# A change to a kernel

A Trainium2 kernel in raw Bass. Each change is traced through the code before it is run; then its result is given, and at the end why.

## The inputs

From the reference program:

~~~python
kernel_name = 'mk_dlrm_tower_d1_rec_r8_8ade28'
~~~

The reference program's inputs, by name, type and shape:

~~~text
r_dense_x: float32 [2048, 128]
ids: int32 [2048, 26]
tbl_0: float32 [1000, 128]
tbl_1: float32 [1000, 128]
tbl_2: float32 [1250, 128]
tbl_3: float32 [12500, 128]
tbl_4: float32 [1000, 128]
tbl_5: float32 [12500, 128]
tbl_6: float32 [125000, 128]
tbl_7: float32 [12500, 128]
tbl_8: float32 [1000, 128]
tbl_9: float32 [1000, 128]
tbl_10: float32 [12500, 128]
tbl_11: float32 [12500, 128]
tbl_12: float32 [1250, 128]
tbl_13: float32 [1000, 128]
tbl_14: float32 [1250, 128]
tbl_15: float32 [1250, 128]
tbl_16: float32 [1250, 128]
tbl_17: float32 [1000, 128]
tbl_18: float32 [1250, 128]
tbl_19: float32 [12500, 128]
tbl_20: float32 [1250, 128]
tbl_21: float32 [1000, 128]
tbl_22: float32 [1250, 128]
tbl_23: float32 [1000, 128]
tbl_24: float32 [12500, 128]
tbl_25: float32 [1250, 128]
W_top1: float32 [479, 512]
b_top1: float32 [512]
W_top2: float32 [512, 256]
b_top2: float32 [256]
W_top3: float32 [256, 1]
~~~

## The kernel

This version passes the check below.

~~~python
from contextlib import ExitStack
import numpy as np
import concourse.bass as bass
from concourse import mybir
F32 = mybir.dt.float32
F32R = mybir.dt.float32r
F16 = mybir.dt.float16
I32 = mybir.dt.int32
ALU = mybir.AluOpType
ACT = mybir.ActivationFunctionType
P = 128
BATCH = 2048
DIM = 128
TABLES = 26
NF = TABLES + 1
QUARTERS = 4
TILES = 4
QCOLS = TILES * P
HID1, HID2 = 512, 256
ONE_HOT = [0, 1, 4, 8, 9, 13]
ONE_HOT_ROWS = 1000
GATHERED = [f for f in range(TABLES) if f not in ONE_HOT]
FEATURES = ONE_HOT + GATHERED + [TABLES]
NO = len(ONE_HOT)
NG = len(GATHERED)
SLOTS = NG + 1
CHUNKS = 8
CROWS = ONE_HOT_ROWS // CHUNKS
OH_BUFS = 3
SBLK = 4
GROUPS = P // SBLK
T_UNITS = [(a, min(8, SLOTS - a)) for a in range(0, SLOTS, 8)]
G_UNITS = 4
G_PER_UNIT = GROUPS // G_UNITS
UNITS = len(T_UNITS) + G_UNITS
HALF_G = 2 * GROUPS
NK = (NF - 1) // 2
ZCOLS = NF + NK
IROWS = 9
PCHUNK = IROWS * NK
PCHUNKS = NF // IROWS
MLP_USES = HID1 // P + HID2 // P + 1
SPREAD = (1, 2, 3)
PER_STEP = NO * CHUNKS // len(SPREAD)
FPAD = 32
def pair_rows():
    rows = []
    for i in range(NF):
        for k in range(1, NK + 1):
            a, b = sorted((FEATURES[i], FEATURES[(i + k) % NF]))
            rows.append(a * (NF - 1) - a * (a - 1) // 2 + b - a - 1)
    return np.array(rows + list(range(len(rows), len(rows) + DIM)))
def dlrm(nc, dense, ids, ids_rows, tables, w1, b1, w2, b2, w3, out):
    with ExitStack() as ctx:
        def sb(name, shape, dt=F32):
            return ctx.enter_context(nc.sbuf_tensor(name, shape, dt))
        def ps(name, shape):
            return ctx.enter_context(nc.psum_tensor(name, shape, F32))
        def sem(name):
            return ctx.enter_context(nc.semaphore(name))
        tab_hi = sb("tab_hi", [P, NO, CHUNKS, DIM], F32R)
        tab_lo = sb("tab_lo", [P, NO, CHUNKS, DIM], F32R)
        looked_up = sb("looked_up", [P, 2, NO, QCOLS])
        rows = sb("rows", [P, TILES, SLOTS, DIM])
        ct = sb("ct", [P, 2, GROUPS, SBLK, FPAD])
        z = sb("z", [P, 2, NF, HALF_G])
        pairs = sb("pairs", [PCHUNK, PCHUNKS, QCOLS])
        dense_t = sb("dense_t", [P, 2, QCOLS])
        h1 = sb("h1", [P, HID1 // P, QCOLS])
        h2 = sb("h2", [P, HID2 // P, QCOLS])
        w1_sb = sb("w1_sb", [P, PCHUNKS + 1, HID1])
        w2_sb = sb("w2_sb", [P, HID1 // P, HID2])
        w3_sb = sb("w3_sb", [P, HID2 // P])
        b1_sb = sb("b1_sb", [P, HID1 // P])
        b2_sb = sb("b2_sb", [P, HID2 // P])
        one_hot = sb("one_hot", [CROWS, OH_BUFS, QCOLS], F32R)
        small = sb("small", [33, BATCH // 2])
        ids16 = small[0:NO, :].bitcast(F16)
        y = small[32:33, 0:QCOLS]
        pick = sb("pick", [NO, NO, CROWS], F16)
        row_no_i = sb("row_no_i", [P, CHUNKS], I32)
        row_no = sb("row_no", [P, CHUNKS])
        ident = sb("ident", [P, P])
        idx = sb("idx", [P, TILES, TABLES], I32)
        raw = h1[:].rearrange("p m n -> p (m n)").rearrange("p (r n) -> p r n", r=2)
        ids_int = ct[0:NO, 0].rearrange("p g s f -> p (g s f)")[:, 0:BATCH].bitcast(I32)
        ring = [ps(f"ring{r}", [P, 2, 512]) for r in range(2)]
        spread_ids = ps("spread_ids", [P, 512])
        table_out = ps("table_out", [P, 512])
        mlp = [ps(f"mlp{r}", [P, 512]) for r in range(2)]
        z_dram = nc.dram_tensor("z_dram", [2, SBLK, 32, ZCOLS, HALF_G], F32, kind="Internal").ap()
        idx_loaded = [sem(f"idx_loaded{t}") for t in range(TILES)]
        dense_loaded = [sem(f"dense_loaded{t}") for t in range(TILES)]
        gathered = [sem(f"gathered{t}") for t in range(TILES)]
        ids_loaded = sem("ids_loaded")
        ids_converted = sem("ids_converted")
        raw_loaded = [sem(f"raw_loaded{r}") for r in range(2)]
        hi_made = sem("hi_made")
        lo_made = sem("lo_made")
        cleared = sem("cleared")
        consts_made = sem("consts_made")
        row_no_made = sem("row_no_made")
        padding_made = sem("padding_made")
        weights_loaded = sem("weights_loaded")
        ids_spread = sem("ids_spread")
        one_hot_made = sem("one_hot_made")
        one_hot_used = sem("one_hot_used")
        table_read = sem("table_read")
        placed = sem("placed")
        ring_filled = sem("ring_filled")
        ring_read_act = sem("ring_read_act")
        ring_read_dve = sem("ring_read_dve")
        z_stored = [sem(f"z_stored{h}") for h in range(2)]
        pairs_loaded = [sem(f"pairs_loaded{h}") for h in range(2)]
        mlp_filled = sem("mlp_filled")
        mlp_read = sem("mlp_read")
        y_stored = sem("y_stored")
        settled = sem("settled")
        block = ctx.enter_context(nc.Block())
        def settle(eng):
            eng.sem_inc(settled, 1)
        def rows_read(q, t):
            return UNITS * (q * TILES + t) + len(T_UNITS)
        def table_rows(f):
            return tables[f].rearrange("(p c) d -> p (c d)", c=CHUNKS)
        def gram_view(r, s):
            return ring[r][32 * s:32 * s + NF, :, 0:4 * SBLK * NF].rearrange(
                "p b (g s f) -> p b g s f", g=4, s=SBLK)[:, :, :, s, :]
        def z_view(t, gu, s):
            at = (t % 2) * GROUPS + gu * G_PER_UNIT
            return z[32 * s:32 * s + NF, t // 2, :, at:at + G_PER_UNIT].rearrange(
                "p f (b g) -> p b g f", b=2)
        @block.sync
        def _(sp):
            def load_idx(q, t):
                sp.dma_start(idx[:, t, :], ids[bass.ds((q * TILES + t) * P, P), :]).then_inc(idx_loaded[t], 16)
            def load_dense(q, t):
                sp.dma_start(rows[:, t, NG, :], dense[bass.ds((q * TILES + t) * P, P), :]).then_inc(
                    dense_loaded[t], 16)
            def load_next(q, t):
                sp.wait_ge(gathered[t], 16 * NG * (q + 1))
                settle(sp)
                load_idx(q + 1, t)
                sp.wait_ge(ring_filled, rows_read(q, t))
                settle(sp)
                load_dense(q + 1, t)
            def regroup(q, t):
                h = t // 2
                sp.wait_ge(ring_read_act, UNITS * (q * TILES + t + 1))
                settle(sp)
                sp.wait_ge(ring_read_dve, G_UNITS * (q * TILES + t + 1))
                settle(sp)
                sp.wait_ge(mlp_filled, MLP_USES * q + 1)
                settle(sp)
                dst = z_dram[h].rearrange("s i j g -> (s i) j g")
                sp.dma_start(dst[:, 0:NF, :], z[:, h, :, :]).then_inc(z_stored[h], 16)
                sp.dma_start(dst[:, NF:ZCOLS, :], z[:, h, 0:NK, :]).then_inc(z_stored[h], 16)
                sp.wait_ge(z_stored[h], 32 * (q + 2))
                settle(sp)
                for c in range(PCHUNKS):
                    for s in range(SBLK):
                        src = bass.AP(z_dram.tensor, z_dram[h, s, c * IROWS, c * IROWS + 1, 0:1].offset,
                                      [[(ZCOLS + 1) * HALF_G, IROWS], [HALF_G, NK], [1, HALF_G]])
                        at = (h * SBLK + s) * HALF_G
                        sp.dma_start(pairs[:, c, at:at + HALF_G], src).then_inc(pairs_loaded[h], 16)
            def store_y(q):
                sp.wait_ge(mlp_read, MLP_USES * (q + 1) + 1)
                settle(sp)
                for h in range(2):
                    n = QCOLS // 2
                    dst = out[bass.ds(q * QCOLS + h * n, n), :].rearrange(
                        "(t s g) o -> o s t g", t=2, s=SBLK)
                    sp.dma_start(dst, y[:, h * n:(h + 1) * n].rearrange(
                        "o (s t g) -> o s t g", s=SBLK, t=2)).then_inc(y_stored, 16)
            sp.sem_inc(y_stored, 32)
            for h in range(2):
                sp.sem_inc(z_stored[h], 32)
            load_idx(0, 0)
            sp.dma_start(ids_int, ids_rows).then_inc(ids_loaded, 16)
            for t in range(1, TILES):
                load_idx(0, t)
            for k, f in enumerate(ONE_HOT):
                if k == 2:
                    for t in range(TILES):
                        load_dense(0, t)
                if k >= 2:
                    sp.wait_ge(lo_made, k - 1)
                sp.dma_start(raw[0:CROWS, k % 2, :], table_rows(f)).then_inc(raw_loaded[k % 2], 16)
            for dst, src in (
                (w1_sb[0:PCHUNK, 0:PCHUNKS, :], w1[0:PCHUNK * PCHUNKS, :].rearrange("(c p) n -> p c n", p=PCHUNK)),
                (w1_sb[:, PCHUNKS, :], w1[PCHUNK * PCHUNKS:PCHUNK * PCHUNKS + DIM, :]),
                (w2_sb[:], w2.rearrange("(c p) n -> p c n", p=P)),
                (w3_sb[:], w3),
                (b1_sb[:], b1),
                (b2_sb[:], b2),
            ):
                sp.dma_start(dst, src).then_inc(weights_loaded, 16)
            sp.wait_ge(padding_made, 2)
            with sp.Fori(0, QUARTERS - 1) as q:
                for t in range(TILES):
                    load_next(q, t)
                    if t % 2:
                        regroup(q, t)
                store_y(q)
            for t in range(1, TILES, 2):
                regroup(QUARTERS - 1, t)
            store_y(QUARTERS - 1)
            sp.wait_ge(y_stored, 32 * (QUARTERS + 1))
        @block.gpsimd
        def _(pool):
            pool.memset(ident[:], 0.0).then_inc(cleared, 1)
            pool.memset(pick[:], 0.0).then_inc(cleared, 1)
            pool.iota(row_no_i[:], [[1, CHUNKS]], base=0, channel_multiplier=CHUNKS).then_inc(consts_made, 1)
            pool.wait_ge(cleared, 2)
            pool.affine_select(out=ident[:], in_=ident[:], compare_op=ALU.not_equal, fill=1.0, base=0,
                               pattern=[[-1, P]], channel_multiplier=1).then_inc(consts_made, 1)
            pool.affine_select(out=pick[:], in_=pick[:], compare_op=ALU.not_equal, fill=1.0, base=0,
                               pattern=[[-1, NO], [0, CROWS]], channel_multiplier=1).then_inc(consts_made, 1)
            def gather(t):
                for s, f in enumerate(GATHERED):
                    pool.indirect_dma_start(
                        rows[:, t, s, :], None, tables[f],
                        bass.IndirectOffsetOnAxis(ap=idx[:, t, f:f + 1], axis=0)).then_inc(gathered[t], 16)
            for t in range(TILES):
                pool.wait_ge(idx_loaded[t], 16)
                gather(t)
            with pool.Fori(1, QUARTERS) as q:
                for t in range(TILES):
                    pool.wait_ge(ring_filled, rows_read(q - 1, t))
                    pool.wait_ge(idx_loaded[t], 16 * (q + 1))
                    settle(pool)
                    gather(t)
        @block.tensor
        def _(pe):
            def spread(q, k):
                pe.wait_ge(one_hot_made, CHUNKS * (q * NO + k))
                settle(pe)
                pe.matmul(spread_ids[0:CROWS, :], pick[:, k, :], ids16[:, bass.ds(q * QCOLS, QCOLS)],
                          start=True, stop=True).then_inc(ids_spread, 1)
            def look_up(q, k, c):
                if c == CHUNKS - 2 and k + 1 < NO:
                    spread(q, k + 1)
                pe.wait_ge(one_hot_made, CHUNKS * (q * NO + k) + c + 1)
                if c == 0:
                    pe.wait_ge(table_read, q * NO + k)
                hot = one_hot[:, (k * CHUNKS + c) % OH_BUFS, :]
                pe.matmul(table_out[:], tab_hi[0:CROWS, k, c, :], hot, start=(c == 0), stop=False)
                pe.matmul(table_out[:], tab_lo[0:CROWS, k, c, :], hot, start=False,
                          stop=(c == CHUNKS - 1)).then_inc(one_hot_used, 1)
            def ring_free(q, t, u):
                w = UNITS * (q * TILES + t) + u
                if isinstance(w, int) and w < 2:
                    return
                pe.wait_ge(ring_read_act, w - 1)
                g = u - 2 - len(T_UNITS)
                if g >= 0:
                    pe.wait_ge(ring_read_dve, G_UNITS * (q * TILES + t) + g + 1)
                elif u < 2:
                    pe.wait_ge(ring_read_dve, G_UNITS * (q * TILES + t) + u - 1)
            def tile(q, t, chunks):
                if chunks and chunks[0] == 0:
                    spread(q + 1, 0)
                pe.wait_ge(gathered[t], 16 * NG * (q + 1))
                pe.wait_ge(dense_loaded[t], 16 * (q + 1))
                for u, (first, n) in enumerate(T_UNITS):
                    r = (UNITS * t + u) % 2
                    ring_free(q, t, u)
                    for i in range(n):
                        mm = pe.transpose(ring[r][:, i // 4, (i % 4) * P:(i % 4 + 1) * P],
                                          rows[:, t, first + i, :], ident[:])
                    mm.then_inc(ring_filled, 1)
                done = 0
                for gu in range(G_UNITS):
                    u = len(T_UNITS) + gu
                    r = (UNITS * t + u) % 2
                    if gu == 0:
                        pe.wait_ge(placed, q * TILES + t + 1)
                        pe.wait_ge(ring_read_act, UNITS * (q * TILES + t) + len(T_UNITS))
                    ring_free(q, t, u)
                    for i in range(G_PER_UNIT):
                        g = gu * G_PER_UNIT + i
                        left = ct[:, t % 2, g].rearrange("p s f -> p (s f)")
                        right = ct[:, t % 2, g, :, 0:NF]
                        n = SBLK * NF
                        mm = pe.matmul(ring[r][:, i // 4, (i % 4) * n:(i % 4 + 1) * n], left, right,
                                       start=True, stop=True)
                        if i == G_PER_UNIT - 1:
                            mm.then_inc(ring_filled, 1)
                        while chunks and done < (g + 1) * len(chunks) // GROUPS:
                            look_up(q + 1, *divmod(chunks[done], CHUNKS))
                            done += 1
            def mlp_layers(q):
                def bank(j):
                    pe.wait_ge(mlp_read, MLP_USES * q + max(j, 1))
                    return mlp[j % 2]
                n1, n2 = HID1 // P, HID2 // P
                for h in range(2):
                    pe.wait_ge(pairs_loaded[h], 16 * PCHUNKS * SBLK * (q + 1))
                for m in range(n1):
                    acc = bank(m)
                    cols = slice(m * P, (m + 1) * P)
                    for c in range(PCHUNKS):
                        pe.matmul(acc[:], w1_sb[0:PCHUNK, c, cols], pairs[:, c, :], start=(c == 0), stop=False)
                    pe.matmul(acc[:], w1_sb[:, PCHUNKS, cols], dense_t[:, q % 2, :],
                              start=False, stop=True).then_inc(mlp_filled, 1)
                for m in range(n2):
                    acc = bank(n1 + m)
                    pe.wait_ge(mlp_read, MLP_USES * q + n1 + 1)
                    for c in range(n1):
                        mm = pe.matmul(acc[:], w2_sb[:, c, m * P:(m + 1) * P], h1[:, c, :],
                                       start=(c == 0), stop=(c == n1 - 1))
                    mm.then_inc(mlp_filled, 1)
                acc = bank(n1 + n2)
                pe.wait_ge(mlp_read, MLP_USES * q + n1 + n2 + 1)
                for c in range(n2):
                    mm = pe.matmul(acc[0:1, :], w3_sb[:, c:c + 1], h2[:, c, :], start=(c == 0), stop=(c == n2 - 1))
                mm.then_inc(mlp_filled, 1)
            pe.sem_inc(mlp_filled, 1)
            pe.wait_ge(consts_made, 3)
            pe.wait_ge(ids_converted, 1)
            spread(0, 0)
            for k in range(NO):
                pe.wait_ge(lo_made, k + 1)
                for c in range(CHUNKS):
                    look_up(0, k, c)
            pe.wait_ge(padding_made, 2)
            tile(0, 0, [])
            pe.wait_ge(weights_loaded, 16 * 6)
            with pe.Fori(0, QUARTERS - 1) as q:
                for t in range(1, TILES):
                    tile(q, t, list(range(PER_STEP * (t - 1), PER_STEP * t)))
                tile(q + 1, 0, [])
                mlp_layers(q)
            for t in range(1, TILES):
                tile(QUARTERS - 1, t, [])
            mlp_layers(QUARTERS - 1)
        @block.scalar
        def _(act):
            def read_table(q, k):
                act.wait_ge(one_hot_used, CHUNKS * (q * NO + k + 1))
                settle(act)
                act.copy(looked_up[:, q % 2, k, :], table_out[:]).then_inc(table_read, 1)
            def tile(q, t, chunks):
                slot = ct[:, t % 2].rearrange("p g s f -> p f s g")
                act.wait_ge(table_read, NO * (q + 1))
                if not (isinstance(q, int) and q * TILES + t == 0):
                    act.wait_ge(ring_filled, rows_read(q, t - 1))
                settle(act)
                for k in range(NO):
                    cp = act.copy(slot[:, k], looked_up[:, q % 2, k, t * P:(t + 1) * P].rearrange(
                        "p (s g) -> p s g", s=SBLK))
                cp.then_inc(placed, 1)
                for u, (first, n) in enumerate(T_UNITS):
                    r = (UNITS * t + u) % 2
                    act.wait_ge(ring_filled, UNITS * (q * TILES + t) + u + 1)
                    settle(act)
                    src = ring[r][:].rearrange("p b n -> p (b n)")
                    if first + n == SLOTS:
                        d = dense_t[:, q % 2, :].rearrange("p (h s t g) -> p h s t g", h=2, s=SBLK, t=2)
                        act.copy(d[:, t // 2, :, t % 2, :],
                                 src[:, (n - 1) * P:n * P].rearrange("p (s g) -> p s g", s=SBLK))
                    act.copy(slot[:, NO + first:NO + first + n],
                             src[:, 0:n * P].rearrange("p (k s g) -> p k s g", k=n, s=SBLK)).then_inc(
                                 ring_read_act, 1)
                for gu in range(G_UNITS):
                    u = len(T_UNITS) + gu
                    act.wait_ge(ring_filled, UNITS * (q * TILES + t) + u + 1)
                    if gu == 0 and t % 2 == 0:
                        act.wait_ge(z_stored[t // 2], 32 * (q + 1))
                    act.copy(z_view(t, gu, 0), gram_view((UNITS * t + u) % 2, 0))
                    act.copy(z_view(t, gu, 1), gram_view((UNITS * t + u) % 2, 1)).then_inc(ring_read_act, 1)
                    if chunks and gu % 2:
                        read_table(q + 1, chunks[gu * PER_STEP // G_UNITS] // CHUNKS)
            def mlp_layers(q):
                n1, n2 = HID1 // P, HID2 // P
                for j in range(n1 + n2):
                    act.wait_ge(mlp_filled, MLP_USES * q + j + 2)
                    dst, bias = (h1[:, j, :], b1_sb[:, j:j + 1]) if j < n1 else (h2[:, j - n1, :],
                                                                                 b2_sb[:, j - n1:j - n1 + 1])
                    act.activation(dst, mlp[j % 2][:], ACT.Relu, bias=bias).then_inc(mlp_read, 1)
                act.wait_ge(mlp_filled, MLP_USES * (q + 1) + 1)
                act.wait_ge(y_stored, 32 * (q + 1))
                act.copy(y, mlp[(n1 + n2) % 2][0:1, :]).then_inc(mlp_read, 1)
            act.sem_inc(mlp_read, 1)
            for k in range(NO):
                act.wait_ge(raw_loaded[k % 2], 16 * (k // 2 + 1))
                act.copy(tab_hi[0:CROWS, k].rearrange("p c d -> p (c d)"), raw[0:CROWS, k % 2, :]).then_inc(
                    hi_made, 1)
                if k >= 1:
                    read_table(0, k - 1)
            read_table(0, NO - 1)
            act.wait_ge(padding_made, 2)
            tile(0, 0, [])
            act.wait_ge(weights_loaded, 16 * 6)
            with act.Fori(0, QUARTERS - 1) as q:
                for t in range(1, TILES):
                    tile(q, t, list(range(PER_STEP * (t - 1), PER_STEP * t)))
                tile(q + 1, 0, [])
                mlp_layers(q)
            for t in range(1, TILES):
                tile(QUARTERS - 1, t, [])
            mlp_layers(QUARTERS - 1)
        @block.vector
        def _(dve):
            def compare(q, k, c):
                if c == 0:
                    dve.wait_ge(ids_spread, q * NO + k + 1)
                if not (isinstance(q, int) and q * NO + k == 0 and c < OH_BUFS):
                    dve.wait_ge(one_hot_used, CHUNKS * (q * NO + k) + c - OH_BUFS + 1)
                dve.tensor_scalar(one_hot[:, (k * CHUNKS + c) % OH_BUFS, :], spread_ids[0:CROWS, :], row_no[0:CROWS, c:c + 1],
                                  None, ALU.is_equal).then_inc(one_hot_made, 1)
            def read_unit(q, t, gu):
                u = len(T_UNITS) + gu
                dve.wait_ge(ring_filled, UNITS * (q * TILES + t) + u + 1)
                if gu == 0 and t % 2 == 0:
                    dve.wait_ge(z_stored[t // 2], 32 * (q + 1))
                dve.tensor_copy(z_view(t, gu, 2), gram_view((UNITS * t + u) % 2, 2))
                dve.tensor_copy(z_view(t, gu, 3), gram_view((UNITS * t + u) % 2, 3)).then_inc(ring_read_dve, 1)
            def tile(q, t, chunks):
                per = len(chunks) // G_UNITS
                for n, chunk in enumerate(chunks):
                    compare(q + 1, *divmod(chunk, CHUNKS))
                    gu = (n - per - 2) // per
                    if n == per * (gu + 1) + 2 and 0 <= gu < G_UNITS - 1:
                        read_unit(q, t, gu)
                for gu in range(G_UNITS - 1 if chunks else 0, G_UNITS):
                    read_unit(q, t, gu)
            dve.wait_ge(consts_made, 3)
            dve.tensor_copy(row_no[:], row_no_i[:]).then_inc(row_no_made, 1)
            dve.wait_ge(ids_loaded, 16)
            dve.tensor_copy(ids16, ids_int).then_inc(ids_converted, 1)
            dve.wait_ge(row_no_made, 1)
            for k in range(NO):
                dve.wait_ge(hi_made, k + 1)
                dve.tensor_tensor(tab_lo[0:CROWS, k].rearrange("p c d -> p (c d)"), raw[0:CROWS, k % 2, :],
                                  tab_hi[0:CROWS, k].rearrange("p c d -> p (c d)").bitcast(F32),
                                  ALU.subtract).then_inc(lo_made, 1)
                for c in range(CHUNKS):
                    compare(0, k, c)
                if k == 0:
                    dve.memset(z[:], 0.0).then_inc(padding_made, 1)
                    dve.memset(ct[:, :, :, :, NF:FPAD], 0.0).then_inc(padding_made, 1)
            dve.wait_ge(padding_made, 2)
            tile(0, 0, [])
            with dve.Fori(0, QUARTERS - 1) as q:
                for t in range(1, TILES):
                    tile(q, t, list(range(PER_STEP * (t - 1), PER_STEP * t)))
                tile(q + 1, 0, [])
            for t in range(1, TILES):
                tile(QUARTERS - 1, t, [])
def kernel(**inputs):
    import concourse.bacc as bacc
    from concourse.bass_utils import run_bass_kernel_spmd
    nc = bacc.Bacc("TRN2", target_bir_lowering=False, num_devices=1)
    ids = np.asarray(inputs["ids"])
    arrays = {name: np.asarray(inputs[name]) for name in
              ["r_dense_x", "W_top2"] + [f"tbl_{f}" for f in range(TABLES)]}
    arrays["ids"] = ids
    arrays["ids_rows"] = ids.T[ONE_HOT]
    arrays["W_top1"] = np.asarray(inputs["W_top1"])[pair_rows()]
    for name in ("b_top1", "b_top2", "W_top3"):
        arrays[name] = np.asarray(inputs[name]).reshape(-1, P).T
    feed, aps = {}, {}
    for name, a in arrays.items():
        a = np.ascontiguousarray(a)
        feed[f"in_{name}"] = a
        aps[name] = nc.dram_tensor(f"in_{name}", a.shape, mybir.dt.from_np(a.dtype), kind="ExternalInput").ap()
    out = nc.dram_tensor("out", (BATCH, 1), F32, kind="ExternalOutput").ap()
    dlrm(nc, aps["r_dense_x"], aps["ids"], aps["ids_rows"], [aps[f"tbl_{f}"] for f in range(TABLES)],
         aps["W_top1"], aps["b_top1"], aps["W_top2"], aps["b_top2"], aps["W_top3"], out)
    return run_bass_kernel_spmd(nc, [feed], core_ids=[0]).results[0]["out"]
~~~

## The check

Each version is built for the chip and then run in the instruction-level simulator with its race detector on. The run must end, and the outputs must be finite and agree with the reference within bounds. A version can fail by a data race, a semaphore race, a deadlock, NaN or inf, wrong values, a read of memory that it has not written, or a refusal by the build. The simulator fills memory that was never written with NaN and refuses most reads of bytes that still belong to an earlier tile.

## Change 1, to the kernel above

~~~diff
--- before.py
+++ after.py
@@ -23,13 +23,13 @@
 FEATURES = ONE_HOT + GATHERED + [TABLES]
 NO = len(ONE_HOT)
 NG = len(GATHERED)
-SLOTS = NG + 1
 CHUNKS = 8
 CROWS = ONE_HOT_ROWS // CHUNKS
 OH_BUFS = 3
+RAW_BUFS = 3
 SBLK = 4
 GROUPS = P // SBLK
-T_UNITS = [(a, min(8, SLOTS - a)) for a in range(0, SLOTS, 8)]
+T_UNITS = [(a, min(8, NG - a)) for a in range(0, NG, 8)]
 G_UNITS = 4
 G_PER_UNIT = GROUPS // G_UNITS
 UNITS = len(T_UNITS) + G_UNITS
@@ -39,9 +39,13 @@
 IROWS = 9
 PCHUNK = IROWS * NK
 PCHUNKS = NF // IROWS
+HALF = QCOLS // 2
 MLP_USES = HID1 // P + HID2 // P + 1
 SPREAD = (1, 2, 3)
 PER_STEP = NO * CHUNKS // len(SPREAD)
+LEAD = 4
+def chunks_due(products):
+    return LEAD + products * (PER_STEP - LEAD) // GROUPS
 FPAD = 32
 def pair_rows():
     rows = []
@@ -50,7 +54,7 @@
             a, b = sorted((FEATURES[i], FEATURES[(i + k) % NF]))
             rows.append(a * (NF - 1) - a * (a - 1) // 2 + b - a - 1)
     return np.array(rows + list(range(len(rows), len(rows) + DIM)))
-def dlrm(nc, dense, ids, ids_rows, tables, w1, b1, w2, b2, w3, out):
+def dlrm(nc, dense_cols, ids, ids_rows, tables, w1, b1, w2, b2, w3, out):
     with ExitStack() as ctx:
         def sb(name, shape, dt=F32):
             return ctx.enter_context(nc.sbuf_tensor(name, shape, dt))
@@ -61,13 +65,13 @@
         tab_hi = sb("tab_hi", [P, NO, CHUNKS, DIM], F32R)
         tab_lo = sb("tab_lo", [P, NO, CHUNKS, DIM], F32R)
         looked_up = sb("looked_up", [P, 2, NO, QCOLS])
-        rows = sb("rows", [P, TILES, SLOTS, DIM])
+        rows = sb("rows", [P, TILES, NG, DIM])
         ct = sb("ct", [P, 2, GROUPS, SBLK, FPAD])
         z = sb("z", [P, 2, NF, HALF_G])
         pairs = sb("pairs", [PCHUNK, PCHUNKS, QCOLS])
-        dense_t = sb("dense_t", [P, 2, QCOLS])
-        h1 = sb("h1", [P, HID1 // P, QCOLS])
-        h2 = sb("h2", [P, HID2 // P, QCOLS])
+        dense_t = sb("dense_t", [P, BATCH])
+        h1 = sb("h1", [P, HID1 // P, HALF])
+        h2 = sb("h2", [P, HID2 // P, HALF])
         w1_sb = sb("w1_sb", [P, PCHUNKS + 1, HID1])
         w2_sb = sb("w2_sb", [P, HID1 // P, HID2])
         w3_sb = sb("w3_sb", [P, HID2 // P])
@@ -76,13 +80,15 @@
         one_hot = sb("one_hot", [CROWS, OH_BUFS, QCOLS], F32R)
         small = sb("small", [33, BATCH // 2])
         ids16 = small[0:NO, :].bitcast(F16)
-        y = small[32:33, 0:QCOLS]
+        y = small[32:33, 0:HALF]
+        zero = sb("zero", [P, 1])
         pick = sb("pick", [NO, NO, CROWS], F16)
         row_no_i = sb("row_no_i", [P, CHUNKS], I32)
         row_no = sb("row_no", [P, CHUNKS])
         ident = sb("ident", [P, P])
         idx = sb("idx", [P, TILES, TABLES], I32)
-        raw = h1[:].rearrange("p m n -> p (m n)").rearrange("p (r n) -> p r n", r=2)
+        raw = z[:].rearrange("p h f g -> p (h f g)")[:, 0:RAW_BUFS * CHUNKS * DIM].rearrange(
+            "p (r n) -> p r n", r=RAW_BUFS)
         ids_int = ct[0:NO, 0].rearrange("p g s f -> p (g s f)")[:, 0:BATCH].bitcast(I32)
         ring = [ps(f"ring{r}", [P, 2, 512]) for r in range(2)]
         spread_ids = ps("spread_ids", [P, 512])
@@ -90,16 +96,17 @@
         mlp = [ps(f"mlp{r}", [P, 512]) for r in range(2)]
         z_dram = nc.dram_tensor("z_dram", [2, SBLK, 32, ZCOLS, HALF_G], F32, kind="Internal").ap()
         idx_loaded = [sem(f"idx_loaded{t}") for t in range(TILES)]
-        dense_loaded = [sem(f"dense_loaded{t}") for t in range(TILES)]
+        dense_loaded = sem("dense_loaded")
         gathered = [sem(f"gathered{t}") for t in range(TILES)]
         ids_loaded = sem("ids_loaded")
         ids_converted = sem("ids_converted")
-        raw_loaded = [sem(f"raw_loaded{r}") for r in range(2)]
+        raw_loaded = [sem(f"raw_loaded{r}") for r in range(RAW_BUFS)]
         hi_made = sem("hi_made")
         lo_made = sem("lo_made")
         cleared = sem("cleared")
         consts_made = sem("consts_made")
         row_no_made = sem("row_no_made")
+        zero_made = sem("zero_made")
         padding_made = sem("padding_made")
         weights_loaded = sem("weights_loaded")
         ids_spread = sem("ids_spread")
@@ -134,23 +141,17 @@
         def _(sp):
             def load_idx(q, t):
                 sp.dma_start(idx[:, t, :], ids[bass.ds((q * TILES + t) * P, P), :]).then_inc(idx_loaded[t], 16)
-            def load_dense(q, t):
-                sp.dma_start(rows[:, t, NG, :], dense[bass.ds((q * TILES + t) * P, P), :]).then_inc(
-                    dense_loaded[t], 16)
             def load_next(q, t):
                 sp.wait_ge(gathered[t], 16 * NG * (q + 1))
                 settle(sp)
                 load_idx(q + 1, t)
-                sp.wait_ge(ring_filled, rows_read(q, t))
-                settle(sp)
-                load_dense(q + 1, t)
             def regroup(q, t):
                 h = t // 2
                 sp.wait_ge(ring_read_act, UNITS * (q * TILES + t + 1))
                 settle(sp)
                 sp.wait_ge(ring_read_dve, G_UNITS * (q * TILES + t + 1))
                 settle(sp)
-                sp.wait_ge(mlp_filled, MLP_USES * q + 1)
+                sp.wait_ge(mlp_filled, MLP_USES * (2 * q + h) + 1)
                 settle(sp)
                 dst = z_dram[h].rearrange("s i j g -> (s i) j g")
                 sp.dma_start(dst[:, 0:NF, :], z[:, h, :, :]).then_inc(z_stored[h], 16)
@@ -163,16 +164,12 @@
                                       [[(ZCOLS + 1) * HALF_G, IROWS], [HALF_G, NK], [1, HALF_G]])
                         at = (h * SBLK + s) * HALF_G
                         sp.dma_start(pairs[:, c, at:at + HALF_G], src).then_inc(pairs_loaded[h], 16)
-            def store_y(q):
-                sp.wait_ge(mlp_read, MLP_USES * (q + 1) + 1)
-                settle(sp)
-                for h in range(2):
-                    n = QCOLS // 2
-                    dst = out[bass.ds(q * QCOLS + h * n, n), :].rearrange(
-                        "(t s g) o -> o s t g", t=2, s=SBLK)
-                    sp.dma_start(dst, y[:, h * n:(h + 1) * n].rearrange(
-                        "o (s t g) -> o s t g", s=SBLK, t=2)).then_inc(y_stored, 16)
-            sp.sem_inc(y_stored, 32)
+            def store_y(q, h):
+                sp.wait_ge(mlp_read, MLP_USES * (2 * q + h + 1) + 1)
+                settle(sp)
+                dst = out[bass.ds(q * QCOLS + h * HALF, HALF), :].rearrange("(t s g) o -> o s t g", t=2, s=SBLK)
+                sp.dma_start(dst, y.rearrange("o (s t g) -> o s t g", s=SBLK, t=2)).then_inc(y_stored, 16)
+            sp.sem_inc(y_stored, 16)
             for h in range(2):
                 sp.sem_inc(z_stored[h], 32)
             load_idx(0, 0)
@@ -180,12 +177,11 @@
             for t in range(1, TILES):
                 load_idx(0, t)
             for k, f in enumerate(ONE_HOT):
-                if k == 2:
-                    for t in range(TILES):
-                        load_dense(0, t)
-                if k >= 2:
-                    sp.wait_ge(lo_made, k - 1)
-                sp.dma_start(raw[0:CROWS, k % 2, :], table_rows(f)).then_inc(raw_loaded[k % 2], 16)
+                if k == RAW_BUFS:
+                    sp.dma_start(dense_t[:], dense_cols).then_inc(dense_loaded, 16)
+                if k >= RAW_BUFS:
+                    sp.wait_ge(lo_made, k - RAW_BUFS + 1)
+                sp.dma_start(raw[0:CROWS, k % RAW_BUFS, :], table_rows(f)).then_inc(raw_loaded[k % RAW_BUFS], 16)
             for dst, src in (
                 (w1_sb[0:PCHUNK, 0:PCHUNKS, :], w1[0:PCHUNK * PCHUNKS, :].rearrange("(c p) n -> p c n", p=PCHUNK)),
                 (w1_sb[:, PCHUNKS, :], w1[PCHUNK * PCHUNKS:PCHUNK * PCHUNKS + DIM, :]),
@@ -195,17 +191,19 @@
                 (b2_sb[:], b2),
             ):
                 sp.dma_start(dst, src).then_inc(weights_loaded, 16)
-            sp.wait_ge(padding_made, 2)
             with sp.Fori(0, QUARTERS - 1) as q:
                 for t in range(TILES):
                     load_next(q, t)
                     if t % 2:
                         regroup(q, t)
-                store_y(q)
-            for t in range(1, TILES, 2):
-                regroup(QUARTERS - 1, t)
-            store_y(QUARTERS - 1)
-            sp.wait_ge(y_stored, 32 * (QUARTERS + 1))
+                    if t == 2:
+                        store_y(q, 0)
+                store_y(q, 1)
+            regroup(QUARTERS - 1, 1)
+            store_y(QUARTERS - 1, 0)
+            regroup(QUARTERS - 1, TILES - 1)
+            store_y(QUARTERS - 1, 1)
+            sp.wait_ge(y_stored, 16 * (2 * QUARTERS + 1))
         @block.gpsimd
         def _(pool):
             pool.memset(ident[:], 0.0).then_inc(cleared, 1)
@@ -261,7 +259,6 @@
                 if chunks and chunks[0] == 0:
                     spread(q + 1, 0)
                 pe.wait_ge(gathered[t], 16 * NG * (q + 1))
-                pe.wait_ge(dense_loaded[t], 16 * (q + 1))
                 for u, (first, n) in enumerate(T_UNITS):
                     r = (UNITS * t + u) % 2
                     ring_free(q, t, u)
@@ -270,6 +267,12 @@
                                           rows[:, t, first + i, :], ident[:])
                     mm.then_inc(ring_filled, 1)
                 done = 0
+                def look_ups(due):
+                    nonlocal done
+                    while chunks and done < due:
+                        look_up(q + 1, *divmod(chunks[done], CHUNKS))
+                        done += 1
+                look_ups(LEAD)
                 for gu in range(G_UNITS):
                     u = len(T_UNITS) + gu
                     r = (UNITS * t + u) % 2
@@ -286,34 +289,38 @@
                                        start=True, stop=True)
                         if i == G_PER_UNIT - 1:
                             mm.then_inc(ring_filled, 1)
-                        while chunks and done < (g + 1) * len(chunks) // GROUPS:
-                            look_up(q + 1, *divmod(chunks[done], CHUNKS))
-                            done += 1
-            def mlp_layers(q):
+                        look_ups(chunks_due(g + 1))
+            def mlp_layers(q, h):
+                used = MLP_USES * (2 * q + h)
+                n1, n2 = HID1 // P, HID2 // P
                 def bank(j):
-                    pe.wait_ge(mlp_read, MLP_USES * q + max(j, 1))
-                    return mlp[j % 2]
-                n1, n2 = HID1 // P, HID2 // P
-                for h in range(2):
-                    pe.wait_ge(pairs_loaded[h], 16 * PCHUNKS * SBLK * (q + 1))
+                    pe.wait_ge(mlp_read, used + j if h + j else MLP_USES * 2 * q + 1)
+                    return mlp[(h * MLP_USES + j) % 2]
+                pe.wait_ge(pairs_loaded[h], 16 * PCHUNKS * SBLK * (q + 1))
+                here = slice(h * HALF, (h + 1) * HALF)
+                dense_half = dense_t[:, bass.ds(q * QCOLS + h * HALF, HALF)].rearrange(
+                    "p (t s g) -> p s t g", t=2, s=SBLK)
                 for m in range(n1):
                     acc = bank(m)
                     cols = slice(m * P, (m + 1) * P)
                     for c in range(PCHUNKS):
-                        pe.matmul(acc[:], w1_sb[0:PCHUNK, c, cols], pairs[:, c, :], start=(c == 0), stop=False)
-                    pe.matmul(acc[:], w1_sb[:, PCHUNKS, cols], dense_t[:, q % 2, :],
+                        pe.matmul(acc[:, 0:HALF], w1_sb[0:PCHUNK, c, cols], pairs[:, c, here],
+                                  start=(c == 0), stop=False)
+                    pe.matmul(acc[:, 0:HALF], w1_sb[:, PCHUNKS, cols], dense_half,
                               start=False, stop=True).then_inc(mlp_filled, 1)
                 for m in range(n2):
                     acc = bank(n1 + m)
-                    pe.wait_ge(mlp_read, MLP_USES * q + n1 + 1)
                     for c in range(n1):
-                        mm = pe.matmul(acc[:], w2_sb[:, c, m * P:(m + 1) * P], h1[:, c, :],
+                        if m == 0:
+                            pe.wait_ge(mlp_read, used + c + 2)
+                        mm = pe.matmul(acc[:, 0:HALF], w2_sb[:, c, m * P:(m + 1) * P], h1[:, c, :],
                                        start=(c == 0), stop=(c == n1 - 1))
                     mm.then_inc(mlp_filled, 1)
                 acc = bank(n1 + n2)
-                pe.wait_ge(mlp_read, MLP_USES * q + n1 + n2 + 1)
                 for c in range(n2):
-                    mm = pe.matmul(acc[0:1, :], w3_sb[:, c:c + 1], h2[:, c, :], start=(c == 0), stop=(c == n2 - 1))
+                    pe.wait_ge(mlp_read, used + n1 + c + 2)
+                    mm = pe.matmul(acc[0:1, 0:HALF], w3_sb[:, c:c + 1], h2[:, c, :],
+                                   start=(c == 0), stop=(c == n2 - 1))
                 mm.then_inc(mlp_filled, 1)
             pe.sem_inc(mlp_filled, 1)
             pe.wait_ge(consts_made, 3)
@@ -329,11 +336,14 @@
             with pe.Fori(0, QUARTERS - 1) as q:
                 for t in range(1, TILES):
                     tile(q, t, list(range(PER_STEP * (t - 1), PER_STEP * t)))
+                    if t == 2:
+                        mlp_layers(q, 0)
                 tile(q + 1, 0, [])
-                mlp_layers(q)
+                mlp_layers(q, 1)
             for t in range(1, TILES):
                 tile(QUARTERS - 1, t, [])
-            mlp_layers(QUARTERS - 1)
+                if t >= 2:
+                    mlp_layers(QUARTERS - 1, t - 2)
         @block.scalar
         def _(act):
             def read_table(q, k):
@@ -347,59 +357,69 @@
                     act.wait_ge(ring_filled, rows_read(q, t - 1))
                 settle(act)
                 for k in range(NO):
-                    cp = act.copy(slot[:, k], looked_up[:, q % 2, k, t * P:(t + 1) * P].rearrange(
+                    act.copy(slot[:, k], looked_up[:, q % 2, k, t * P:(t + 1) * P].rearrange(
                         "p (s g) -> p s g", s=SBLK))
-                cp.then_inc(placed, 1)
+                act.copy(slot[:, NF - 1], dense_t[:, bass.ds((q * TILES + t) * P, P)].rearrange(
+                    "p (s g) -> p s g", s=SBLK)).then_inc(placed, 1)
                 for u, (first, n) in enumerate(T_UNITS):
                     r = (UNITS * t + u) % 2
                     act.wait_ge(ring_filled, UNITS * (q * TILES + t) + u + 1)
-                    settle(act)
                     src = ring[r][:].rearrange("p b n -> p (b n)")
-                    if first + n == SLOTS:
-                        d = dense_t[:, q % 2, :].rearrange("p (h s t g) -> p h s t g", h=2, s=SBLK, t=2)
-                        act.copy(d[:, t // 2, :, t % 2, :],
-                                 src[:, (n - 1) * P:n * P].rearrange("p (s g) -> p s g", s=SBLK))
                     act.copy(slot[:, NO + first:NO + first + n],
                              src[:, 0:n * P].rearrange("p (k s g) -> p k s g", k=n, s=SBLK)).then_inc(
                                  ring_read_act, 1)
                 for gu in range(G_UNITS):
                     u = len(T_UNITS) + gu
+                    if chunks and gu == 1:
+                        read_table(q + 1, chunks[0] // CHUNKS)
                     act.wait_ge(ring_filled, UNITS * (q * TILES + t) + u + 1)
                     if gu == 0 and t % 2 == 0:
                         act.wait_ge(z_stored[t // 2], 32 * (q + 1))
                     act.copy(z_view(t, gu, 0), gram_view((UNITS * t + u) % 2, 0))
                     act.copy(z_view(t, gu, 1), gram_view((UNITS * t + u) % 2, 1)).then_inc(ring_read_act, 1)
-                    if chunks and gu % 2:
-                        read_table(q + 1, chunks[gu * PER_STEP // G_UNITS] // CHUNKS)
-            def mlp_layers(q):
+                    if chunks and gu == G_UNITS - 1:
+                        read_table(q + 1, chunks[-1] // CHUNKS)
+            def mlp_layers(q, h):
+                used = MLP_USES * (2 * q + h)
                 n1, n2 = HID1 // P, HID2 // P
                 for j in range(n1 + n2):
-                    act.wait_ge(mlp_filled, MLP_USES * q + j + 2)
+                    act.wait_ge(mlp_filled, used + j + 2)
                     dst, bias = (h1[:, j, :], b1_sb[:, j:j + 1]) if j < n1 else (h2[:, j - n1, :],
                                                                                  b2_sb[:, j - n1:j - n1 + 1])
-                    act.activation(dst, mlp[j % 2][:], ACT.Relu, bias=bias).then_inc(mlp_read, 1)
-                act.wait_ge(mlp_filled, MLP_USES * (q + 1) + 1)
-                act.wait_ge(y_stored, 32 * (q + 1))
-                act.copy(y, mlp[(n1 + n2) % 2][0:1, :]).then_inc(mlp_read, 1)
+                    act.activation(dst, mlp[(h * MLP_USES + j) % 2][:, 0:HALF], ACT.Relu, bias=bias).then_inc(
+                        mlp_read, 1)
+                act.wait_ge(mlp_filled, used + MLP_USES + 1)
+                act.wait_ge(y_stored, 16 * (2 * q + h + 1))
+                act.copy(y, mlp[(h * MLP_USES + n1 + n2) % 2][0:1, 0:HALF]).then_inc(mlp_read, 1)
             act.sem_inc(mlp_read, 1)
+            act.wait_ge(ids_loaded, 16)
+            act.copy(ids16, ids_int).then_inc(ids_converted, 1)
             for k in range(NO):
-                act.wait_ge(raw_loaded[k % 2], 16 * (k // 2 + 1))
-                act.copy(tab_hi[0:CROWS, k].rearrange("p c d -> p (c d)"), raw[0:CROWS, k % 2, :]).then_inc(
+                act.wait_ge(raw_loaded[k % RAW_BUFS], 16 * (k // RAW_BUFS + 1))
+                act.copy(tab_hi[0:CROWS, k].rearrange("p c d -> p (c d)"), raw[0:CROWS, k % RAW_BUFS, :]).then_inc(
                     hi_made, 1)
                 if k >= 1:
                     read_table(0, k - 1)
+            act.wait_ge(lo_made, NO)
+            act.wait_ge(zero_made, 1)
+            act.copy(z[:].rearrange("p h f g -> p (h f g)"), zero[:].broadcast_to([P, 2 * NF * HALF_G])).then_inc(
+                padding_made, 1)
             read_table(0, NO - 1)
             act.wait_ge(padding_made, 2)
+            act.wait_ge(dense_loaded, 16)
             tile(0, 0, [])
             act.wait_ge(weights_loaded, 16 * 6)
             with act.Fori(0, QUARTERS - 1) as q:
                 for t in range(1, TILES):
                     tile(q, t, list(range(PER_STEP * (t - 1), PER_STEP * t)))
+                    if t == 2:
+                        mlp_layers(q, 0)
                 tile(q + 1, 0, [])
-                mlp_layers(q)
+                mlp_layers(q, 1)
             for t in range(1, TILES):
                 tile(QUARTERS - 1, t, [])
-            mlp_layers(QUARTERS - 1)
+                if t >= 2:
+                    mlp_layers(QUARTERS - 1, t - 2)
         @block.vector
         def _(dve):
             def compare(q, k, c):
@@ -417,28 +437,27 @@
                 dve.tensor_copy(z_view(t, gu, 2), gram_view((UNITS * t + u) % 2, 2))
                 dve.tensor_copy(z_view(t, gu, 3), gram_view((UNITS * t + u) % 2, 3)).then_inc(ring_read_dve, 1)
             def tile(q, t, chunks):
-                per = len(chunks) // G_UNITS
+                after = [chunks_due((gu + 1) * G_PER_UNIT - 1) + OH_BUFS - 1 for gu in range(G_UNITS)]
                 for n, chunk in enumerate(chunks):
                     compare(q + 1, *divmod(chunk, CHUNKS))
-                    gu = (n - per - 2) // per
-                    if n == per * (gu + 1) + 2 and 0 <= gu < G_UNITS - 1:
+                    if n in after:
+                        read_unit(q, t, after.index(n))
+                for gu in range(G_UNITS):
+                    if after[gu] >= len(chunks):
                         read_unit(q, t, gu)
-                for gu in range(G_UNITS - 1 if chunks else 0, G_UNITS):
-                    read_unit(q, t, gu)
             dve.wait_ge(consts_made, 3)
             dve.tensor_copy(row_no[:], row_no_i[:]).then_inc(row_no_made, 1)
-            dve.wait_ge(ids_loaded, 16)
-            dve.tensor_copy(ids16, ids_int).then_inc(ids_converted, 1)
+            dve.memset(zero[:], 0.0).then_inc(zero_made, 1)
             dve.wait_ge(row_no_made, 1)
             for k in range(NO):
                 dve.wait_ge(hi_made, k + 1)
-                dve.tensor_tensor(tab_lo[0:CROWS, k].rearrange("p c d -> p (c d)"), raw[0:CROWS, k % 2, :],
+                dve.tensor_tensor(tab_lo[0:CROWS, k].rearrange("p c d -> p (c d)"), raw[0:CROWS, k % RAW_BUFS, :],
                                   tab_hi[0:CROWS, k].rearrange("p c d -> p (c d)").bitcast(F32),
                                   ALU.subtract).then_inc(lo_made, 1)
                 for c in range(CHUNKS):
                     compare(0, k, c)
                 if k == 0:
-                    dve.memset(z[:], 0.0).then_inc(padding_made, 1)
+                    dve.wait_ge(ids_converted, 1)
                     dve.memset(ct[:, :, :, :, NF:FPAD], 0.0).then_inc(padding_made, 1)
             dve.wait_ge(padding_made, 2)
             tile(0, 0, [])
@@ -454,9 +473,10 @@
     nc = bacc.Bacc("TRN2", target_bir_lowering=False, num_devices=1)
     ids = np.asarray(inputs["ids"])
     arrays = {name: np.asarray(inputs[name]) for name in
-              ["r_dense_x", "W_top2"] + [f"tbl_{f}" for f in range(TABLES)]}
+              ["W_top2"] + [f"tbl_{f}" for f in range(TABLES)]}
     arrays["ids"] = ids
     arrays["ids_rows"] = ids.T[ONE_HOT]
+    arrays["dense_cols"] = np.asarray(inputs["r_dense_x"]).T
     arrays["W_top1"] = np.asarray(inputs["W_top1"])[pair_rows()]
     for name in ("b_top1", "b_top2", "W_top3"):
         arrays[name] = np.asarray(inputs[name]).reshape(-1, P).T
@@ -466,6 +486,6 @@
         feed[f"in_{name}"] = a
         aps[name] = nc.dram_tensor(f"in_{name}", a.shape, mybir.dt.from_np(a.dtype), kind="ExternalInput").ap()
     out = nc.dram_tensor("out", (BATCH, 1), F32, kind="ExternalOutput").ap()
-    dlrm(nc, aps["r_dense_x"], aps["ids"], aps["ids_rows"], [aps[f"tbl_{f}"] for f in range(TABLES)],
+    dlrm(nc, aps["dense_cols"], aps["ids"], aps["ids_rows"], [aps[f"tbl_{f}"] for f in range(TABLES)],
          aps["W_top1"], aps["b_top1"], aps["W_top2"], aps["b_top2"], aps["W_top3"], out)
     return run_bass_kernel_spmd(nc, [feed], core_ids=[0]).results[0]["out"]
~~~

### Trace

1. Hunks in order.
- Constants: `SLOTS` goes; `RAW_BUFS=3`, `HALF=256`, `LEAD=4` and `chunks_due` come.
- Buffers: `rows` loses its dense slot, `dense_t` becomes [P, 2048], `h1`/`h2` are halved, `y` is 256 wide, `zero` is new, and `raw` moves from `h1` onto `z`.
- Semaphores: one `dense_loaded`, three `raw_loaded`, and `zero_made`.
- SP: dense row loads go, `regroup` has a new `mlp_filled` count, `store_y` runs per half, and the `padding_made` wait is removed.
- PE: four early look-ups per tile, and an MLP per half with finer waits.
- ACT: dense copied into slot 26, a settle removed, `read_table` moved, `ids16` conversion and the `z` fill taken over.
- DVE: new `after` schedule, `z` memset and ids conversion removed.
- Host: `dense_cols` is the transposed dense input.

2. Shapes. NG=20 gives units (0,8),(8,8),(16,4), still three, so `UNITS`=7 and ring parity holds. SBUF: `rows` −2048 bytes, `dense_t` +4096, `h1` −4096, `h2` −2048, `zero` small. The total falls. `raw` needs 3072 of the 3456 columns of `z`.

3. Is a `raw` slot overwritten early? k=3 reuses slot 0 after `lo_made` ≥ 1, k=4 after 2, k=5 after 3. Each subtract follows `hi_made`, so ACT's read is covered too. `raw_loaded[k % 3]` expects 16 for k=0..2 and 32 for k=3..5. Counts agree.

4. Does the `z` fill hit live `raw`? ACT runs `act.wait_ge(lo_made, NO)` first. Can that wait stall? The sixth subtract needs `hi_made` 6, already issued, and compares of k=4, whose look-ups need `table_read` 4, done at ACT's k=4. `read_table(0,4)` needs 40 look-ups, all reachable. DVE first writes `z` after `padding_made` 2, which needs both the ACT fill and the `ct` memset. SP reads `z` only after both ring-read counts, downstream of that wait. `zero` is guarded by `zero_made`; its step-0 source is a read only.

5. ids: the DMA into `ct` precedes ACT's copy through `ids_loaded`. The `ct` padding memset follows `ids_converted`. One-hot ids lie below 1000, so fp16 is exact. PE still waits `ids_converted`.

6. Dense: SP loads [128, 2048] once and ACT waits `dense_loaded` before `tile(0,0)`. Slot 26 is `NF - 1`, the same feature as the old NO+20. The copy carries `placed`, which PE awaits before products. The wait `rows_read(q, t-1)` already proves the products of t−2 finished, so overwriting `ct[:, t%2]` is safe. PE reads `dense_t` after `pairs_loaded`, downstream of ACT's tiles, hence of `dense_loaded`.

7. Does the dense operand order match? `pairs` columns in half h are (s, t%2, g), 64 per s. `dense_half` rearranges natural (t s g) to s t g, strides 32, 128, 1. That is three free dimensions; SBUF's page in the Trainium skill describes operands as up to four step/count pairs. A flat output with a multi-dimensional moving operand already occurs in the Gram product. `store_y` inverts the same order.

8. PE look-ups against DVE and ACT in a tile with 16 chunks. Done before the final product of units 0..3: 6, 9, 12, 15 look-ups. `after` = 8, 11, 14, 17.
- Compare 8 needs the spread issued at look-up 6, which comes at product 8, right after unit 0 is signalled; that spread needs 8 compares, already made. It also needs 6 used. Closed.
- Compare 11 needs 9 used: available before unit 1 ends. Unit 1 needs look-ups 0..8, thus 9 compares, and no DVE ring wait.
- Unit 2 waits `read_unit(0)`; look-ups to 11 need compares to 11, issued before `read_unit(1)` blocks anything. Compare 14 needs 12 used, before unit 2 ends.
- Unit 3 waits `read_unit(1)`. Look-up 14's spread needs 16 compares; compare 15 needs 13 used, reached at product 24. No cycle.

9. ACT's moved `read_table` at unit 1 waits for chunk 7, due at product 11, inside unit 1. PE enters unit 1 needing only transposes read by ACT. Look-up 8 then waits for that table read, which ACT performs before waiting on unit 1. The last read follows unit 3's copies and needs chunk 15, issued right after product 32. The next tile's first `LEAD` look-up waits for that read; ACT does it before the next tile, or before the MLP at t=2. For t=1 all six earlier reads are done.

10. MLP banks. Use U = 14q+7h+j; its bank is U%2, last used at U−2, whose read brings `mlp_read` to U. `used + j` = U; for h=j=0 it waits 14q+1. `h1[c]` waits used+c+2, exactly that activation; `h2[c]` waits used+4+c+2. ACT overwrites `h1` only after fill U, and since matmuls complete in order the previous half's reads are over. `bank` and ACT's index agree.

11. `regroup`: h=0 waits 14q+1, so (q−1,1) is done; h=1 waits 14q+8, so (q,0) is done, hence (q−1,1). Both protect `pairs` and the earlier `z_dram` reads. PE runs (q,0) after tile 2, before SP's third-tile regroup, so no cycle. `store_y(q,0)` holds SP until that MLP; tile 3 needs only indices loaded an iteration earlier. (q,1) needs `pairs_loaded[1]` of 192(q+1), twelve DMAs each time.

12. `y`: initial 16, ACT waits 16(2q+h+1), one store per half, final 16·9=144. First trip 16, middle (q=1,h=1) 64, last 128. Matches.

13. Removed settle in the transpose reads: the wait stays directly before the copies, and the register-addressed write that stood there is gone. Other PSUM reads here, such as the Gram and MLP reads, have a wait without settle. `settled` is never waited on. The removed SP waits guarded the deleted dense loads and `z` padding, covered in step 4.

14. PSUM: banks 4+1+1+2=8. DVE and ACT reads of a Gram unit are in different quadrants; PE refills await both reads through `ring_free`. DVE's late read of unit 3 is awaited before unit 1 of the next tile uses that ring.

15. Weighing: no fault stands. The riskiest new access is `raw` laid over `z`, closed by `act.wait_ge(lo_made, NO)`; next comes the interleaving of step 8. Remaining doubt is about builder acceptance of the three-free-dimension moving operand. The forecast is a pass.

Verdict before the run: it passes the check (chance of passing: 87 in 100).

### Result

The version passed the check.

## Why change 1 passed

A near version deadlocked:

~~~text
DeadlockException: Deadlock detected!
simulate(): machine quiescent with 18 timeline(s) still parked — deadlock:
  Core 0: PE waits for ACT, ACT waits for PE.
  The program has branches, so an instruction said to be still to come may never run.
  Core 0: PE is stuck at I-1202 (Matmult, kernel.py:245): table_read (Sem125) is 6 and must be >= 7. ACT I-2321 (TensorCopy, kernel.py:352) would add 1, but comes 3 instructions after I-3402, where ACT is stuck; 5 more instructions would add to it.
[cut]
~~~

From that version to this one:

~~~diff
--- before.py
+++ after.py
@@ -371,9 +371,9 @@
                 for gu in range(G_UNITS):
                     u = len(T_UNITS) + gu
+                    if chunks and gu == 1:
+                        read_table(q + 1, chunks[0] // CHUNKS)
                     act.wait_ge(ring_filled, UNITS * (q * TILES + t) + u + 1)
                     if gu == 0 and t % 2 == 0:
                         act.wait_ge(z_stored[t // 2], 32 * (q + 1))
-                    if chunks and gu == 1:
-                        read_table(q + 1, chunks[0] // CHUNKS)
                     act.copy(z_view(t, gu, 0), gram_view((UNITS * t + u) % 2, 0))
                     act.copy(z_view(t, gu, 1), gram_view((UNITS * t + u) % 2, 1)).then_inc(ring_read_act, 1)
~~~

The easiest place to break is the order inside ACT's Gram loop. By `chunks_due`, PE issues the eighth look-up after product 11 and the ninth after product 14. Unit 1 is signalled only by product 16. The ninth look-up is chunk 8, with c = 0, so it first waits `pe.wait_ge(table_read, q * NO + k)`. In the first trip at t = 1, where it runs as `look_up(q + 1, ...)`, that is 6 + 1 = 7.

ACT must therefore drain `table_out` before it waits for unit 1. The passing version does so: `read_table(q + 1, chunks[0] // CHUNKS)` stands before `act.wait_ge(ring_filled, ...)`. It needs only the eighth look-up, which waits for nothing that ACT still owes.

The near version has the same call after that wait. ACT waits for product 16, while PE, in order, stands before product 15 at the ninth look-up. The message shows this: PE stuck with `table_read` at 6 and 7 needed, and the ACT instruction that would add 1 three instructions beyond where ACT is stuck. The message does not print ACT's wait; the differing lines make it the `ring_filled` wait of unit 1.

The rule comes from the code's own counts and the message: in one engine's own order, a wait must not precede that engine's increment on which the wait's own fulfilment depends. The chip was not run.

The trace in hindsight. Step 9 decided it: it placed chunk 7 at product 11, inside unit 1, and said that look-up 8 waits for the table read "which ACT performs before waiting on unit 1". That is exactly the order whose reversal deadlocked. Step 8's look-up counts 6, 9, 12, 15 and the `after` list 8, 11, 14, 17 recount correctly. Step 15 ranked `raw` over `z` as riskiest, though the near run failed at the interleaving it placed second. The pass settles the doubt about the builder accepting `dense_half` as a moving operand.

To carry over. When look-ups are moved earlier among matrix products, find the product after which PE first waits on another engine's read, and check that this engine reads before it waits for a signal that a later product gives.
